# Embedding lookups, pairwise feature dot products and a three-layer MLP

A Trainium2 kernel in raw Bass, and a series of changes to it. Each change is traced through the code, then its result is given.

The kernel handles 2048 samples in eight blocks of 256, with one instruction stream per engine and explicit semaphores between them. GpSimd gathers rows for 16 features and PE transposes them in groups of four; the other 11 features (in block 0 only 7 of them, the remaining 4 being gathered too) are looked up by one-hot masks from the vector engine, multiplied on PE with tables split into `tab_hi` and `tab_lo`. The scalar engine copies both kinds of result into `samples`, PE forms the pairwise dot products per sample, and these go through `dots_dram` to be laid out as the columns of `zT`. PE then runs the three layers, for blocks 0 to 5 while later blocks are being looked up, with the scalar and vector engines applying the activations and the hi/lo splits. The sync queue issues the other loads and stores and waits on the other engines' counts, such as `mask_ready`, `dots_ps_empty` and `mlp_ps_empty`, before it reuses a buffer or sends a result.

## The inputs

The reference program's inputs, by name, type and shape:

~~~text
dense_ctx: float32 [2048, 16]
ids: int32 [2048, 27]
tbl_0: float32 [1250, 128]
tbl_1: float32 [12500, 128]
tbl_2: float32 [1000, 128]
tbl_3: float32 [1000, 128]
tbl_4: float32 [1250, 128]
tbl_5: float32 [1250, 128]
tbl_6: float32 [1000, 128]
tbl_7: float32 [1000, 128]
tbl_8: float32 [1000, 128]
tbl_9: float32 [125000, 128]
tbl_10: float32 [12500, 128]
tbl_11: float32 [12500, 128]
tbl_12: float32 [1000, 128]
tbl_13: float32 [12500, 128]
tbl_14: float32 [1250, 128]
tbl_15: float32 [12500, 128]
tbl_16: float32 [1000, 128]
tbl_17: float32 [1250, 128]
tbl_18: float32 [1250, 128]
tbl_19: float32 [1000, 128]
tbl_20: float32 [12500, 128]
tbl_21: float32 [1250, 128]
tbl_22: float32 [1000, 128]
tbl_23: float32 [12500, 128]
tbl_24: float32 [1000, 128]
tbl_25: float32 [12500, 128]
tbl_26: float32 [1000, 128]
W_top1: float32 [367, 512]
b_top1: float32 [512]
W_top2: float32 [512, 256]
b_top2: float32 [256]
W_top3: float32 [256, 1]
~~~

## The kernel

This version passes the check below.

~~~python
import concourse.bass as bass
from concourse import mybir
from contextlib import ExitStack
P = 128
BATCH, D = 2048, 128
FEATURES = 27
DENSE = 16
ONEHOT = [2, 3, 6, 7, 8, 12, 16, 19, 22, 24, 26]
GATHERED = [f for f in range(FEATURES) if f not in ONEHOT]
NG, NO = len(GATHERED), len(ONEHOT)
NO_FIRST = 7
LATE = ONEHOT[NO_FIRST:]
DMA_RING = 4096
BLK = 256
BLOCKS = BATCH // BLK
TILES = BLK // P
NT = BATCH // P
QUAD = 4
NQ = BLK // QUAD
PAD = P // QUAD
VOCAB = 1000
CHUNKS = 8
VP = VOCAB // CHUNKS
PART = 2
PARTS = CHUNKS // PART
MASK_RING = 3
IDB_RING = 4
GROUP = 4
NGR = NG // GROUP
NGR_FIRST = NGR + len(LATE) // GROUP
SLOTS = GATHERED + ONEHOT
SLOT = FEATURES + 1
RING = 5
def looked_up(b):
    return NO if b > 0 else NO_FIRST
def pairs(b):
    return (looked_up(b) + 1) // 2
def lookup(b, f):
    return f if b == 0 else NO_FIRST + NO * (b - 1) + f
def pair(b, v):
    return v if b == 0 else pairs(0) + pairs(1) * (b - 1) + v
def groups(t):
    return NGR if t >= TILES else NGR_FIRST
def group(t, g):
    return NGR_FIRST * min(t, TILES) + NGR * max(t - TILES, 0) + g
def group_slot(g):
    return GROUP * g if g < NGR else NG + NO_FIRST
UNIT_Q = 8
UNITS = NQ // UNIT_Q
UNITS_TILE = UNITS // TILES
H1, H2 = 512, 256
M1, M2 = H1 // P, H2 // P
MLP_STEPS = M1 + M2 + 1
MLP_FREED = M2 + 1
STRIDE = FEATURES + 1
KMAX = 13
I_CHUNKS = [(0, 9), (9, 18), (18, 26)]
DENSE_HALF = DENSE // 2
DENSE_AT = 9 * KMAX
FAR_AT = 8 * KMAX
BIAS_AT = FAR_AT + 13
K_ROWS = [DENSE_AT + DENSE_HALF, DENSE_AT + DENSE_HALF, BIAS_AT + 1]
PARTS_UNTIL = [6, 12, 18, 24, 29, 34, 39, NO * PARTS]
SPLIT_Z_AT, LAYER1_AT, SPLIT_H1_AT, LAYER2_AT, LAYER3_AT = 3, (3, 4, 5, 6), (5, 7), 7, 0
GROUPS_AT = {0: [0], 1: [1], 2: [2], 3: [3, 4]}
FIRST_GROUPS_AT = {1: 0, 2: 1, 3: 2, 5: 3, 6: 4}
def unit_parts(u):
    return [(k // PARTS, k % PARTS) for k in range(PARTS_UNTIL[u - 1] if u > 0 else 0, PARTS_UNTIL[u])]
def build(nc, ids_gather, ids_onehot, dense, tables, w1, b1, w2, b2, w3, y):
    f32, f32r, i32 = mybir.dt.float32, mybir.dt.float32r, mybir.dt.int32
    ALU = mybir.AluOpType
    ACT = mybir.ActivationFunctionType
    dots_dram = nc.dram_tensor("dots_dram", (BLOCKS, P, FEATURES * NQ), f32).ap()
    with ExitStack() as ctx:
        def sb(name, shape, dt):
            return ctx.enter_context(nc.sbuf_tensor(name, shape, dt))
        def pb(name, shape):
            return ctx.enter_context(nc.psum_tensor(name, shape, f32))
        def sem(name):
            return ctx.enter_context(nc.semaphore(name))
        tab_hi = sb("tab_hi", [P, NO, CHUNKS, D], f32r)
        tab_lo = sb("tab_lo", [P, NO, CHUNKS, D], f32r)
        emb = sb("emb", [P, 2, BLK * SLOT], f32)
        rows = sb("rows", [P, RING, GROUP, D], f32)
        idx = sb("idx", [P, group(NT, 0) * GROUP], i32)
        idb = sb("idb", [P, IDB_RING, BLK], i32)
        mask = sb("mask", [P, MASK_RING, PART, BLK], f32r)
        dots = sb("dots", [P, 2, FEATURES * NQ], f32)
        zT = sb("zT", [P, 3, BLK], f32)
        z_hi = sb("z_hi", [P, 3, BLK], f32r)
        z_lo = sb("z_lo", [P, 3, BLK], f32r)
        w1_hi = sb("w1_hi", [P, 3, H1], f32r)
        w1_lo = sb("w1_lo", [P, 3, H1], f32r)
        w2_hi = sb("w2_hi", [P, M1, H2], f32r)
        w2_lo = sb("w2_lo", [P, M1, H2], f32r)
        w3_sb = sb("w3_sb", [P, M2], f32)
        b2_sb = sb("b2_sb", [P, M2], f32)
        h1_hi = sb("h1_hi", [P, M1, BLK], f32r)
        h1_lo = sb("h1_lo", [P, M1, BLK], f32r)
        h2 = sb("h2", [P, M2, BLK], f32)
        ident = sb("ident", [P, P], f32)
        cmp_i = sb("cmp_i", [P, CHUNKS], i32)
        cmp = sb("cmp", [P, CHUNKS], f32)
        STAGES = 7
        staged = [emb[0:VP, 1, k * CHUNKS * D:(k + 1) * CHUNKS * D] for k in range(STAGES)]
        w1_staged = dots[:, 1, 0:3 * H1].rearrange("p (c n) -> p c n", c=3)
        w2_staged = [zT[:, c, :] for c in range(3)] + [h2[:, 0, :]]
        samples = [emb[:, k, :].rearrange("p (b s) -> p b s", s=SLOT) for k in range(2)]
        y_sb = h2[0:1, 0, :]
        tile_ps = pb("tile_ps", [P, 2, 512])
        onehot_ps = pb("onehot_ps", [P, 2, 512])
        dots_ps = pb("dots_ps", [P, 2, 512])
        mlp_ps = pb("mlp_ps", [P, 2, 512])
        idx_in = sem("idx_in")
        table_in = [sem(f"table_in{f}") for f in range(NO)]
        idb_in = [sem(f"idb_in{k}") for k in range(IDB_RING)]
        w1_in = sem("w1_in")
        weights_in = sem("weights_in")
        gathered = [sem(f"gathered{k}") for k in range(RING)]
        ident_zeroed = sem("ident_zeroed")
        ident_ready = sem("ident_ready")
        cmp_iota = sem("cmp_iota")
        cmp_ready = sem("cmp_ready")
        hi_ready = sem("hi_ready")
        lo_ready = sem("lo_ready")
        dots_ps_zero = sem("dots_ps_zero")
        mask_ready = sem("mask_ready")
        mask_used = sem("mask_used")
        tile_ps_full = sem("tile_ps_full")
        tile_ps_empty = sem("tile_ps_empty")
        onehot_ps_empty = sem("onehot_ps_empty")
        dots_ps_full = sem("dots_ps_full")
        dots_ps_empty = sem("dots_ps_empty")
        mlp_ps_full = sem("mlp_ps_full")
        mlp_ps_empty = sem("mlp_ps_empty")
        dots_out = [sem(f"dots_out{k}") for k in range(2)]
        last_out = [sem(f"last_out{q}") for q in range(TILES)]
        z_in = [sem(f"z_in{c}") for c in range(3)]
        last_z_in = [sem(f"last_z_in{c}") for c in range(3)]
        dense_in = sem("dense_in")
        z_hi_ready = sem("z_hi_ready")
        z_split = sem("z_split")
        w1_hi_ready = sem("w1_hi_ready")
        w1_lo_ready = sem("w1_lo_ready")
        w2_hi_ready = sem("w2_hi_ready")
        w2_lo_ready = sem("w2_lo_ready")
        ones_ready = sem("ones_ready")
        h1_hi_ready = sem("h1_hi_ready")
        h1_split = sem("h1_split")
        y_out = sem("y_out")
        block = ctx.enter_context(nc.Block())
        LAST = BLOCKS - 1
        @block.sync
        def _(sp):
            def load_idb(b, f):
                n = lookup(b, f)
                if n >= IDB_RING:
                    sp.wait_ge(mask_ready, PARTS * (n - IDB_RING + 1))
                sp.dma_start(idb[:, n % IDB_RING, :],
                             ids_onehot[f:f + 1, b * BLK:(b + 1) * BLK].broadcast_to([P, BLK])
                             ).then_inc(idb_in[n % IDB_RING], 16)
            def load_table(f):
                if f >= STAGES:
                    sp.wait_ge(lo_ready, f - STAGES + 1)
                for a, z in ((0, 112), (112, VP)):
                    sp.dma_start(staged[f % STAGES][a:z, :],
                                 tables[ONEHOT[f]].rearrange("(p c) d -> p (c d)", c=CHUNKS)[a:z, :]
                                 ).then_inc(table_in[f], 16)
            def load_weights():
                row = 0
                for c, rows_in in enumerate(K_ROWS[:2] + [BIAS_AT]):
                    sp.dma_start(w1_staged[0:rows_in, c, :], w1[row:row + rows_in, :]).then_inc(w1_in, 16)
                    row += rows_in
                sp.dma_start(w1_staged[BIAS_AT:BIAS_AT + 1, 2, :], b1).then_inc(w1_in, 16)
                for c in range(M1):
                    sp.dma_start(w2_staged[c], w2[c * P:(c + 1) * P, :]).then_inc(weights_in, 16)
                sp.dma_start(w3_sb[:, :], w3).then_inc(weights_in, 16)
                sp.dma_start(b2_sb[:, :], b2).then_inc(weights_in, 16)
            def load_dense(b):
                if b == 0:
                    sp.wait_ge(ones_ready, 1)
                else:
                    sp.wait_ge(z_split, 3 * b)
                sp.dma_start(zT[DENSE_AT:DENSE_AT + DENSE_HALF, 0:2, :],
                             dense[:, b * BLK:(b + 1) * BLK].rearrange("(c p) x -> p c x", c=2)
                             ).then_inc(dense_in, 16)
            def store_dots(b, at, src, ng, landed):
                for s in range(QUAD):
                    dst = bass.AP(dots_dram.tensor, b * P * FEATURES * NQ + at + s * ng,
                                  [[FEATURES * QUAD * ng, PAD], [QUAD * ng, FEATURES], [1, ng]])
                    sp.dma_start(dst, src[PAD * s:PAD * (s + 1), :].rearrange("p (j g) -> p j g", g=ng)
                                 ).then_inc(landed, 16)
            def load_z(b, at, cols, ng, arrived):
                row, first = QUAD * ng, b * P * FEATURES * NQ + at
                for c, (a, z) in enumerate(I_CHUNKS):
                    src = bass.AP(dots_dram.tensor, first + (STRIDE * a + 1) * row,
                                  [[row, KMAX], [STRIDE * row, z - a], [1, row]])
                    sp.dma_start(zT[0:(z - a) * KMAX, c, cols], src).then_inc(arrived[c], 16)
                src = bass.AP(dots_dram.tensor, first + (KMAX + 1) * row, [[STRIDE * row, 13], [1, row]])
                sp.dma_start(zT[FAR_AT:FAR_AT + 13, 2, cols], src).then_inc(arrived[2], 16)
            def store_y(b):
                sp.wait_ge(mlp_ps_empty, MLP_FREED * (b + 1))
                sp.dma_start(y[0:1, b * BLK:(b + 1) * BLK], y_sb).then_inc(y_out, 16)
            sp.dma_start(idx[:, :], ids_gather).then_inc(idx_in, 16)
            for f in range(IDB_RING):
                load_idb(0, f)
                load_table(f)
            for f in range(IDB_RING, NO_FIRST):
                load_table(f)
                load_idb(0, f)
            for f in range(NO_FIRST, NO):
                load_table(f)
                load_idb(1, f - NO_FIRST)
            load_weights()
            for b in range(BLOCKS):
                if b > 0:
                    sp.wait_ge(dots_ps_empty, UNITS * b)
                    store_dots(b - 1, 0, dots[:, (b - 1) % 2, :], NQ, dots_out[(b - 1) % 2])
                if b < LAST:
                    load_idb(b + 1, 4)
                if b > 0:
                    load_dense(b - 1)
                    sp.wait_ge(dots_out[(b - 1) % 2], 16 * QUAD * ((b - 1) // 2 + 1))
                    load_z(b - 1, 0, slice(0, BLK), NQ, z_in)
                if b < LAST:
                    load_idb(b + 1, 5)
                if b >= 2:
                    store_y(b - 2)
                if b < LAST:
                    for f in range(6, NO):
                        load_idb(b + 1, f)
                if b + 2 < BLOCKS:
                    for f in range(IDB_RING):
                        load_idb(b + 2, f)
            half = FEATURES * NQ // TILES
            for q in range(TILES):
                sp.wait_ge(dots_ps_empty, UNITS * LAST + UNITS_TILE * (q + 1))
                store_dots(LAST, q * P * half, dots[:, LAST % 2, q * half:(q + 1) * half], NQ // TILES,
                           last_out[q])
            load_dense(LAST)
            for q in range(TILES):
                sp.wait_ge(last_out[q], 16 * QUAD)
                load_z(LAST, q * P * half, slice(q * P, (q + 1) * P), NQ // TILES,
                       z_in if q == 0 else last_z_in)
            store_y(LAST - 1)
            sp.wait_ge(y_out, 16 * LAST)
            store_y(LAST)
            sp.wait_ge(y_out, 16 * BLOCKS)
        @block.gpsimd
        def _(pool):
            nc.gpsimd.iota(cmp_i[:, :], pattern=[[1, CHUNKS]], base=0, channel_multiplier=CHUNKS
                           ).then_inc(cmp_iota, 1)
            nc.gpsimd.memset(ident[:, :], 0.0).then_inc(ident_zeroed, 1)
            pool.wait_ge(ident_zeroed, 1)
            nc.gpsimd.affine_select(out=ident[:, :], in_=ident[:, :], compare_op=ALU.not_equal, fill=1.0,
                                    base=0, pattern=[[-1, P]], channel_multiplier=1).then_inc(ident_ready, 1)
            pool.wait_ge(ident_ready, 1)
            pool.wait_ge(idx_in, 16)
            for t in range(NT):
                for g in range(groups(t)):
                    n = group(t, g)
                    if n >= RING:
                        pool.wait_ge(tile_ps_full, n - RING + 1)
                    for i in range(GROUP):
                        feature, at = SLOTS[group_slot(g) + i], GROUP * n + i
                        nc.gpsimd.indirect_dma_start(
                            rows[:, n % RING, i, :], None, tables[feature][:, :],
                            bass.IndirectOffsetOnAxis(idx[:, at:at + 1], 0)
                            ).then_inc(gathered[n % RING], 16)
        @block.scalar
        def _(act):
            def split_hi(f):
                act.wait_ge(table_in[f], 32)
                nc.scalar.copy(tab_hi[0:VP, f, :, :].rearrange("p c d -> p (c d)"), staged[f % STAGES]
                               ).then_inc(hi_ready, 1)
            def empty_onehot(b, v):
                a, z = 2 * v, min(2 * v + 2, looked_up(b))
                act.wait_ge(mask_used, PARTS * lookup(b, z))
                nc.scalar.copy(samples[b % 2][:, :, NG + a:NG + z],
                               onehot_ps[:, pair(b, v) % 2, 0:(z - a) * BLK].rearrange(
                                   "p (k b) -> p b k", k=z - a)
                               ).then_inc(onehot_ps_empty, 1)
            def empty_group(t, g):
                b, q, at = t // TILES, t % TILES, group_slot(g)
                n = group(t, g)
                act.wait_ge(tile_ps_full, n + 1)
                nc.scalar.copy(samples[b % 2][:, q * P:(q + 1) * P, at:at + GROUP],
                               tile_ps[:, n % 2, :].rearrange("p (k b) -> p b k", k=GROUP)
                               ).then_inc(tile_ps_empty, 1)
            def empty_dots(b, u):
                act.wait_ge(dots_ps_full, UNITS * b + u + 1)
                if u == 0 and b == 1:
                    act.wait_ge(w1_lo_ready, 1)
                if u == 0 and b >= 2:
                    act.wait_ge(dots_out[b % 2], 16 * QUAD * (b // 2))
                if b < LAST:
                    dst = dots[:, b % 2, :].rearrange("p (j g) -> p j g", g=NQ)
                    at = u * UNIT_Q
                else:
                    q = u // UNITS_TILE
                    dst = dots[:, b % 2, :].rearrange("p (q j g) -> p q j g", q=TILES, j=FEATURES)[:, q]
                    at = u % UNITS_TILE * UNIT_Q
                nc.scalar.copy(dst[:, :, at:at + UNIT_Q],
                               dots_ps[:, u % 2, 0:UNIT_Q * FEATURES].rearrange("p (c j) -> p j c", c=UNIT_Q)
                               ).then_inc(dots_ps_empty, 1)
            def relu1(b, k):
                act.wait_ge(mlp_ps_full, MLP_STEPS * b + 2 * k + 2)
                nc.scalar.activation(h1_hi[:, 2 * k:2 * k + 2, :].rearrange("p m b -> p (m b)"),
                                     mlp_ps[:, k, :], ACT.Relu).then_inc(h1_hi_ready, 1)
            def relu2(b):
                if b > 0:
                    act.wait_ge(y_out, 16 * b)
                for m in range(M2):
                    act.wait_ge(mlp_ps_full, MLP_STEPS * b + M1 + m + 1)
                    nc.scalar.activation(h2[:, m, :], mlp_ps[:, m, 0:BLK], ACT.Relu, bias=b2_sb[:, m:m + 1]
                                         ).then_inc(mlp_ps_empty, 1)
            def empty_y(b):
                act.wait_ge(mlp_ps_full, MLP_STEPS * (b + 1))
                if b < LAST:
                    dst = y_sb.rearrange("p (g s) -> p g s", s=QUAD)
                    src = mlp_ps[0:1, 0, 0:BLK].rearrange("p (s g) -> p g s", s=QUAD)
                else:
                    dst = y_sb.rearrange("p (q g s) -> p q g s", q=TILES, s=QUAD)
                    src = mlp_ps[0:1, 0, 0:BLK].rearrange("p (q s g) -> p q g s", q=TILES, s=QUAD)
                nc.scalar.copy(dst, src).then_inc(mlp_ps_empty, 1)
            def split_w1_hi():
                act.wait_ge(w1_in, 16 * 4)
                for c in range(3):
                    moved = nc.scalar.copy(w1_hi[0:K_ROWS[c], c, :], w1_staged[0:K_ROWS[c], c, :])
                moved.then_inc(w1_hi_ready, 1)
            def split_w2_hi():
                act.wait_ge(weights_in, 16 * (M1 + 2))
                for c in range(M1):
                    moved = nc.scalar.copy(w2_hi[:, c, :], w2_staged[c])
                moved.then_inc(w2_hi_ready, 1)
            split_hi(0)
            split_hi(1)
            for f in range(NO_FIRST):
                split_hi(f + 2)
                if f % 2 == 1 or f == NO_FIRST - 1:
                    empty_onehot(0, f // 2)
                if f in FIRST_GROUPS_AT:
                    empty_group(0, FIRST_GROUPS_AT[f])
            for f in range(NO_FIRST + 2, NO):
                split_hi(f)
            for b in range(BLOCKS):
                for u in range(UNITS):
                    t = TILES * b + u // UNITS_TILE + 1
                    for g in GROUPS_AT[u % UNITS_TILE]:
                        if t < NT and g < groups(t):
                            if t == TILES and g == 0:
                                act.wait_ge(lo_ready, NO)
                            empty_group(t, g)
                    empty_dots(b, u)
                    if b < LAST:
                        for f, h in unit_parts(u):
                            if h == PARTS - 1 and (f % 2 == 1 or f == NO - 1):
                                if b == 0 and f == 1:
                                    act.wait_ge(lo_ready, NO)
                                empty_onehot(b + 1, f // 2)
                    if b == 0 and u == 4:
                        split_w1_hi()
                    if b == 0 and u == 5:
                        split_w2_hi()
                    if b > 1 and u == LAYER3_AT:
                        empty_y(b - 2)
                    if 0 < b < LAST:
                        for k in range(M1 // 2):
                            if u == LAYER1_AT[2 * k + 1]:
                                relu1(b - 1, k)
                        if u == LAYER2_AT:
                            relu2(b - 1)
            for b in (LAST - 1, LAST):
                for k in range(M1 // 2):
                    relu1(b, k)
                relu2(b)
                empty_y(b)
        @block.vector
        def _(dve):
            def masks(b, f, h):
                k = lookup(b, f)
                if h == 0:
                    dve.wait_ge(idb_in[k % IDB_RING], 16 * (k // IDB_RING + 1))
                n = PARTS * k + h
                if n >= MASK_RING:
                    dve.wait_ge(mask_used, n - MASK_RING + 1)
                for c in range(PART):
                    at = h * PART + c
                    made = nc.vector.tensor_scalar(mask[0:VP, n % MASK_RING, c, :],
                                                   idb[0:VP, k % IDB_RING, :],
                                                   cmp[0:VP, at:at + 1], None, ALU.is_equal)
                made.then_inc(mask_ready, 1)
            def split_lo(f):
                dve.wait_ge(hi_ready, f + 1)
                nc.vector.tensor_tensor(
                    tab_lo[0:VP, f, :, :].rearrange("p c d -> p (c d)"), staged[f % STAGES],
                    tab_hi[0:VP, f, :, :].rearrange("p c d -> p (c d)").bitcast(f32),
                    ALU.subtract).then_inc(lo_ready, 1)
            def split_w1_lo():
                dve.wait_ge(w1_hi_ready, 1)
                for c in range(3):
                    made = nc.vector.tensor_tensor(w1_lo[0:K_ROWS[c], c, :], w1_staged[0:K_ROWS[c], c, :],
                                                   w1_hi[0:K_ROWS[c], c, :].bitcast(f32), ALU.subtract)
                made.then_inc(w1_lo_ready, 1)
            def split_w2_lo():
                dve.wait_ge(w2_hi_ready, 1)
                for c in range(M1):
                    made = nc.vector.tensor_tensor(w2_lo[:, c, :], w2_staged[c],
                                                   w2_hi[:, c, :].bitcast(f32), ALU.subtract)
                made.then_inc(w2_lo_ready, 1)
                dve.wait_ge(w2_lo_ready, 1)
                nc.vector.memset(zT[BIAS_AT // 32 * 32:P, 2, :], 1.0).then_inc(ones_ready, 1)
            def split_z(b, c):
                if c == 0:
                    dve.wait_ge(dense_in, 16 * (b + 1))
                dve.wait_ge(z_in[c], (32 if c == 2 else 16) * (b + 1))
                if b == LAST:
                    dve.wait_ge(last_z_in[c], 32 if c == 2 else 16)
                nc.vector.tensor_copy(z_hi[0:K_ROWS[c], c, :], zT[0:K_ROWS[c], c, :]
                                      ).then_inc(z_hi_ready, 1)
                dve.wait_ge(z_hi_ready, 3 * b + c + 1)
                nc.vector.tensor_tensor(z_lo[0:K_ROWS[c], c, :], zT[0:K_ROWS[c], c, :],
                                        z_hi[0:K_ROWS[c], c, :].bitcast(f32), ALU.subtract
                                        ).then_inc(z_split, 1)
            def split_h1(b, k):
                dve.wait_ge(h1_hi_ready, M1 // 2 * b + k + 1)
                lo, hi = [x[:, 2 * k:2 * k + 2, :].rearrange("p m b -> p (m b)") for x in (h1_lo, h1_hi)]
                nc.vector.scalar_tensor_tensor(lo, mlp_ps[:, k, :], 0.0, hi.bitcast(f32), ALU.max,
                                               ALU.subtract).then_inc(h1_split, 1)
            dve.wait_ge(cmp_iota, 1)
            nc.vector.tensor_copy(cmp[:, :], cmp_i[:, :]).then_inc(cmp_ready, 1)
            nc.vector.memset(dots_ps[:, :, :], 0.0).then_inc(dots_ps_zero, 1)
            dve.wait_ge(cmp_ready, 1)
            for f in range(NO_FIRST):
                for h in range(PARTS):
                    if f == 0 and h == PARTS - 1:
                        split_lo(0)
                    if h == PARTS - 1:
                        split_lo(f + 1)
                    masks(0, f, h)
            for b in range(BLOCKS):
                for u in range(UNITS):
                    if b < LAST:
                        for i, (f, h) in enumerate(unit_parts(u)):
                            masks(b + 1, f, h)
                            if b == 0 and h == PARTS - 1 and NO_FIRST + 1 + f < NO:
                                split_lo(NO_FIRST + 1 + f)
                            if b > 0 and u == SPLIT_Z_AT and i % 2 == 1:
                                split_z(b - 1, i // 2)
                            if b > 0 and i == 1 and u in SPLIT_H1_AT:
                                split_h1(b - 1, SPLIT_H1_AT.index(u))
                    if b == 0 and u == 4:
                        split_w1_lo()
                    if b == 0 and u == 5:
                        split_w2_lo()
            for b in (LAST - 1, LAST):
                for c in range(3):
                    split_z(b, c)
                for k in range(M1 // 2):
                    split_h1(b, k)
        @block.tensor
        def _(pe):
            def onehot(b, f, h):
                n = pair(b, f // 2)
                if f % 2 == 0 and h == 0 and n >= 2:
                    pe.wait_ge(onehot_ps_empty, n - 1)
                if b == 0 and h == 0:
                    pe.wait_ge(lo_ready, f + 1)
                if b == 1 and h == 0 and f >= NO_FIRST:
                    pe.wait_ge(lo_ready, f + 1)
                out = onehot_ps[:, n % 2, f % 2 * BLK:(f % 2 + 1) * BLK]
                k = PARTS * lookup(b, f) + h
                pe.wait_ge(mask_ready, k + 1)
                for c in range(PART):
                    at = h * PART + c
                    nc.tensor.matmul(out, tab_hi[0:VP, f, at, :], mask[0:VP, k % MASK_RING, c, :],
                                     start=(at == 0), stop=False)
                    done = nc.tensor.matmul(out, tab_lo[0:VP, f, at, :], mask[0:VP, k % MASK_RING, c, :],
                                            start=False, stop=(at == CHUNKS - 1))
                done.then_inc(mask_used, 1)
            def tile_group(t, g):
                n = group(t, g)
                if n >= 2:
                    pe.wait_ge(tile_ps_empty, n - 1)
                pe.wait_ge(gathered[n % RING], 16 * GROUP * (n // RING + 1))
                for i in range(GROUP):
                    done = nc.tensor.transpose(tile_ps[:, n % 2, i * P:(i + 1) * P], rows[:, n % RING, i, :],
                                               ident[:, :])
                done.then_inc(tile_ps_full, 1)
            def dot_unit(b, u):
                n = UNITS * b + u
                if n >= 2:
                    pe.wait_ge(dots_ps_empty, n - 1)
                if u % UNITS_TILE == 0:
                    pe.wait_ge(tile_ps_empty, group(TILES * b + u // UNITS_TILE + 1, 0))
                    pe.wait_ge(onehot_ps_empty, pair(b + 1, 0))
                for i in range(UNIT_Q):
                    for s in range(QUAD):
                        sample = samples[b % 2][:, (u * UNIT_Q + i) * QUAD + s, 0:FEATURES]
                        done = nc.tensor.matmul(
                            dots_ps[PAD * s:PAD * s + FEATURES, u % 2, i * FEATURES:(i + 1) * FEATURES],
                            sample, sample, start=True, stop=True)
                done.then_inc(dots_ps_full, 1)
            def product(out, w_hi, w_lo, x_hi, x_lo, first, last):
                nc.tensor.matmul(out, w_hi, x_hi, start=first, stop=False)
                nc.tensor.matmul(out, w_lo, x_hi, start=False, stop=False)
                return nc.tensor.matmul(out, w_hi, x_lo, start=False, stop=last)
            def layer1(b, m):
                if m == 0 and b > 0:
                    pe.wait_ge(mlp_ps_empty, MLP_FREED * b)
                if m == 0 and b == 0:
                    pe.wait_ge(w1_lo_ready, 1)
                for c in range(3):
                    if m == 0:
                        pe.wait_ge(z_split, 3 * b + c + 1)
                    k, cols = K_ROWS[c], slice(m * P, (m + 1) * P)
                    done = product(mlp_ps[:, m // 2, m % 2 * BLK:(m % 2 + 1) * BLK],
                                   w1_hi[0:k, c, cols], w1_lo[0:k, c, cols],
                                   z_hi[0:k, c, :], z_lo[0:k, c, :], c == 0, c == 2)
                done.then_inc(mlp_ps_full, 1)
            def layer2(b):
                if b == 0:
                    pe.wait_ge(w2_lo_ready, 1)
                for m in range(M2):
                    for c in range(M1):
                        if m == 0 and c % 2 == 0:
                            pe.wait_ge(h1_split, M1 // 2 * b + c // 2 + 1)
                        cols = slice(m * P, (m + 1) * P)
                        done = product(mlp_ps[:, m, 0:BLK], w2_hi[:, c, cols], w2_lo[:, c, cols],
                                       h1_hi[:, c, :], h1_lo[:, c, :], c == 0, c == M1 - 1)
                    done.then_inc(mlp_ps_full, 1)
            def layer3(b):
                if b == 0:
                    pe.wait_ge(weights_in, 16 * (M1 + 2))
                for c in range(M2):
                    pe.wait_ge(mlp_ps_empty, MLP_FREED * b + c + 1)
                    done = nc.tensor.matmul(mlp_ps[0:1, 0, 0:BLK], w3_sb[:, c:c + 1], h2[:, c, :],
                                            start=(c == 0), stop=(c == M2 - 1))
                done.then_inc(mlp_ps_full, 1)
            pe.wait_ge(ident_ready, 1)
            for f in range(NO_FIRST):
                for h in range(PARTS):
                    onehot(0, f, h)
                if f in FIRST_GROUPS_AT:
                    tile_group(0, FIRST_GROUPS_AT[f])
            pe.wait_ge(dots_ps_zero, 1)
            for b in range(BLOCKS):
                for u in range(UNITS):
                    t = TILES * b + u // UNITS_TILE + 1
                    for g in GROUPS_AT[u % UNITS_TILE]:
                        if t < NT and g < groups(t):
                            tile_group(t, g)
                    dot_unit(b, u)
                    if b < LAST:
                        for f, h in unit_parts(u):
                            onehot(b + 1, f, h)
                    if b > 1 and u == LAYER3_AT:
                        layer3(b - 2)
                    if 0 < b < LAST:
                        if u in LAYER1_AT:
                            layer1(b - 1, LAYER1_AT.index(u))
                        if u == LAYER2_AT:
                            layer2(b - 1)
            for b in (LAST - 1, LAST):
                for m in range(M1):
                    layer1(b, m)
                layer2(b)
                layer3(b)
def pair_column(a, c):
    i, j = min(a, c), max(a, c)
    return j * (j - 1) // 2 + i
def layer1_rows():
    pairs = FEATURES * (FEATURES - 1) // 2
    def pair(row):
        return pair_column(SLOTS[row // FEATURES], SLOTS[row % FEATURES])
    order = []
    for c, (a, z) in enumerate(I_CHUNKS):
        order += [pair(STRIDE * i + k) for k in range(1, KMAX + 1) for i in range(a, z)]
        if c < 2:
            order += [pairs + c * DENSE_HALF + i for i in range(DENSE_HALF)]
    order += [pair(STRIDE * i + KMAX + 1) for i in range(13)]
    return order
def kernel(**inputs):
    import numpy as _np
    import concourse.bacc as _bacc
    from concourse import mybir as _mybir
    from concourse.bass_utils import run_bass_kernel_spmd as _run
    nc = _bacc.Bacc("TRN2", target_bir_lowering=False, num_devices=1,
                    dynamic_dma_scratch_size=DMA_RING)
    ids = _np.asarray(inputs["ids"])
    dense = _np.asarray(inputs["dense_ctx"])
    split = (BLOCKS - 1) * BLK
    arrays = {
        "ids_gather": _np.stack([ids[t * P:(t + 1) * P, SLOTS[group_slot(g) + i]] for t in range(NT)
                                 for g in range(groups(t)) for i in range(GROUP)], axis=1),
        "ids_onehot": ids[:, ONEHOT].T,
        "dense": _np.concatenate([
            dense[:split].reshape(BLOCKS - 1, NQ, QUAD, DENSE).transpose(3, 0, 2, 1).reshape(DENSE, -1),
            dense[split:].reshape(TILES, NQ // TILES, QUAD, DENSE).transpose(3, 0, 2, 1).reshape(DENSE, -1),
        ], axis=1),
        "w1": _np.asarray(inputs["W_top1"])[layer1_rows(), :],
        "b1": _np.asarray(inputs["b_top1"]).reshape(1, H1),
        "w2": _np.asarray(inputs["W_top2"]),
        "b2": _np.asarray(inputs["b_top2"]).reshape(M2, P).T,
        "w3": _np.asarray(inputs["W_top3"]).reshape(M2, P).T,
    }
    for f in range(FEATURES):
        arrays[f"tbl_{f}"] = _np.asarray(inputs[f"tbl_{f}"])
    arrays = {k: _np.ascontiguousarray(v) for k, v in arrays.items()}
    aps = {k: nc.dram_tensor(k, v.shape, _mybir.dt.from_np(v.dtype), kind="ExternalInput").ap()
           for k, v in arrays.items()}
    y = nc.dram_tensor("y", (1, BATCH), _mybir.dt.float32, kind="ExternalOutput").ap()
    build(nc, aps["ids_gather"], aps["ids_onehot"], aps["dense"], [aps[f"tbl_{f}"] for f in range(FEATURES)],
          aps["w1"], aps["b1"], aps["w2"], aps["b2"], aps["w3"], y)
    r = _run(nc, [arrays], core_ids=[0])
    return r.results[0]["y"].reshape(BATCH, 1)
~~~

## The check

Each version is built for the chip and then run in the instruction-level simulator with its race detector on. The run must end, and the outputs must be finite and agree with the reference within bounds. A version can fail by a data race (a PSUM bank conflict among them), a semaphore race, a deadlock, NaN or inf, wrong values, a read of memory that it has not written, or a refusal by the build. The simulator fills memory that was never written with NaN and refuses most reads of bytes that still belong to an earlier tile.

## Change 1, to the kernel above

~~~diff
--- before.py
+++ after.py
@@ -134,7 +134,7 @@
         mlp_ps_full = sem("mlp_ps_full")
         mlp_ps_empty = sem("mlp_ps_empty")
         dots_out = [sem(f"dots_out{k}") for k in range(2)]
-        last_out = [sem(f"last_out{q}") for q in range(TILES)]
+        last_out = sem("last_out")
         z_in = [sem(f"z_in{c}") for c in range(3)]
         last_z_in = [sem(f"last_z_in{c}") for c in range(3)]
         dense_in = sem("dense_in")
@@ -236,10 +236,10 @@
             for q in range(TILES):
                 sp.wait_ge(dots_ps_empty, UNITS * LAST + UNITS_TILE * (q + 1))
                 store_dots(LAST, q * P * half, dots[:, LAST % 2, q * half:(q + 1) * half], NQ // TILES,
-                           last_out[q])
+                           last_out)
             load_dense(LAST)
             for q in range(TILES):
-                sp.wait_ge(last_out[q], 16 * QUAD)
+                sp.wait_ge(last_out, 16 * QUAD * (q + 1))
                 load_z(LAST, q * P * half, slice(q * P, (q + 1) * P), NQ // TILES,
                        z_in if q == 0 else last_z_in)
             store_y(LAST - 1)
~~~

The change replaces the two per-half semaphores `last_out[q]` with one `last_out`, which all eight stores of the last block increment and on which each half waits for `16 * QUAD * (q + 1)`. Two things are to be checked: whether `last_out` at `16 * QUAD` proves that the first half's four stores have landed, and whether the second `load_z` starts only after its own half is in `dots_dram`.

The loop that calls `store_dots` runs twice, and each call issues `QUAD` = 4 transfers of 16 each onto `last_out`. The loop that waits stands after it, so all eight transfers, 128 in total, have been issued when `sp.wait_ge(last_out, 16 * QUAD * (q + 1))` first asks for 64.

The Trainium skill, page "DMA: Bandwidth & Descriptors", states that a transfer's increments come from SDMA engines that finish independently, and that transfers in flight on one semaphore can fill each other's count. Each store has an outermost size of `PAD` = 32 on both sides, so it runs on 16 engines. Eight engines done with all eight transfers give 8 * 8 = 64, while the other eight still owe their share of the first half. The count of 64 does not prove the first four stores.

At q = 1 the wait asks for 128, the sum of all eight transfers, so the second `load_z` is ordered. The wait for 64 can be met by stores of either half, a semaphore race, and on a chip the first `load_z` could read stale bytes of `dots_dram`.

Verdict: it fails with a semaphore race.

Result: the version failed with a semaphore race.

~~~text
SemaphoreRace: SP (I-362) waits for semaphore $141 last_out >= 64, which can be met by SP (I-350) (incremented it to 16), SP (I-351) (incremented it to 32), SP (I-352) (incremented it to 48), SP (I-353) (incremented it to 64) and also by SP (I-355) (incremented it to 80), SP (I-356) (incremented it to 96), SP (I-357) (incremented it to 112), SP (I-358) (incremented it to 128): on hardware the wait may pass after either.
~~~

## Change 2, to the kernel above

~~~diff
--- before.py
+++ after.py
@@ -98,6 +98,7 @@
         h1_hi = sb("h1_hi", [P, M1, BLK], f32r)
         h1_lo = sb("h1_lo", [P, M1, BLK], f32r)
         h2 = sb("h2", [P, M2, BLK], f32)
+        y_sb = sb("y_sb", [P, BLOCKS, TILES], f32)
         ident = sb("ident", [P, P], f32)
         cmp_i = sb("cmp_i", [P, CHUNKS], i32)
         cmp = sb("cmp", [P, CHUNKS], f32)
@@ -106,7 +107,6 @@
         w1_staged = dots[:, 1, 0:3 * H1].rearrange("p (c n) -> p c n", c=3)
         w2_staged = [zT[:, c, :] for c in range(3)] + [h2[:, 0, :]]
         samples = [emb[:, k, :].rearrange("p (b s) -> p b s", s=SLOT) for k in range(2)]
-        y_sb = h2[0:1, 0, :]
         tile_ps = pb("tile_ps", [P, 2, 512])
         onehot_ps = pb("onehot_ps", [P, 2, 512])
         dots_ps = pb("dots_ps", [P, 2, 512])
@@ -200,7 +200,13 @@
                 sp.dma_start(zT[FAR_AT:FAR_AT + 13, 2, cols], src).then_inc(arrived[2], 16)
             def store_y(b):
                 sp.wait_ge(mlp_ps_empty, MLP_FREED * (b + 1))
-                sp.dma_start(y[0:1, b * BLK:(b + 1) * BLK], y_sb).then_inc(y_out, 16)
+                for q in range(TILES):
+                    if b < LAST:
+                        at, into = b * BLK + QUAD // TILES * q, [[1, QUAD // TILES], [QUAD, NQ], [1, 1]]
+                    else:
+                        at, into = b * BLK + P * q, [[1, QUAD], [QUAD, NQ // TILES], [1, 1]]
+                    sp.dma_start(bass.AP(y.tensor, at, into), y_sb[:, b, q:q + 1],
+                                 allow_slow_non_contiguous=True).then_inc(y_out, 16)
             sp.dma_start(idx[:, :], ids_gather).then_inc(idx_in, 16)
             for f in range(IDB_RING):
                 load_idb(0, f)
@@ -243,9 +249,8 @@
                 load_z(LAST, q * P * half, slice(q * P, (q + 1) * P), NQ // TILES,
                        z_in if q == 0 else last_z_in)
             store_y(LAST - 1)
-            sp.wait_ge(y_out, 16 * LAST)
             store_y(LAST)
-            sp.wait_ge(y_out, 16 * BLOCKS)
+            sp.wait_ge(y_out, 16 * TILES * BLOCKS)
         @block.gpsimd
         def _(pool):
             nc.gpsimd.iota(cmp_i[:, :], pattern=[[1, CHUNKS]], base=0, channel_multiplier=CHUNKS
@@ -308,21 +313,13 @@
                 nc.scalar.activation(h1_hi[:, 2 * k:2 * k + 2, :].rearrange("p m b -> p (m b)"),
                                      mlp_ps[:, k, :], ACT.Relu).then_inc(h1_hi_ready, 1)
             def relu2(b):
-                if b > 0:
-                    act.wait_ge(y_out, 16 * b)
                 for m in range(M2):
                     act.wait_ge(mlp_ps_full, MLP_STEPS * b + M1 + m + 1)
                     nc.scalar.activation(h2[:, m, :], mlp_ps[:, m, 0:BLK], ACT.Relu, bias=b2_sb[:, m:m + 1]
                                          ).then_inc(mlp_ps_empty, 1)
             def empty_y(b):
                 act.wait_ge(mlp_ps_full, MLP_STEPS * (b + 1))
-                if b < LAST:
-                    dst = y_sb.rearrange("p (g s) -> p g s", s=QUAD)
-                    src = mlp_ps[0:1, 0, 0:BLK].rearrange("p (s g) -> p g s", s=QUAD)
-                else:
-                    dst = y_sb.rearrange("p (q g s) -> p q g s", q=TILES, s=QUAD)
-                    src = mlp_ps[0:1, 0, 0:BLK].rearrange("p (q s g) -> p q g s", q=TILES, s=QUAD)
-                nc.scalar.copy(dst, src).then_inc(mlp_ps_empty, 1)
+                nc.scalar.copy(y_sb[:, b, :], mlp_ps[:, 0, 0:TILES]).then_inc(mlp_ps_empty, 1)
             def split_w1_hi():
                 act.wait_ge(w1_in, 16 * 4)
                 for c in range(3):
@@ -532,10 +529,11 @@
             def layer3(b):
                 if b == 0:
                     pe.wait_ge(weights_in, 16 * (M1 + 2))
-                for c in range(M2):
-                    pe.wait_ge(mlp_ps_empty, MLP_FREED * b + c + 1)
-                    done = nc.tensor.matmul(mlp_ps[0:1, 0, 0:BLK], w3_sb[:, c:c + 1], h2[:, c, :],
-                                            start=(c == 0), stop=(c == M2 - 1))
+                for q in range(TILES):
+                    for c in range(M2):
+                        pe.wait_ge(mlp_ps_empty, MLP_FREED * b + c + 1)
+                        done = nc.tensor.matmul(mlp_ps[:, 0, q:q + 1], h2[:, c, q * P:(q + 1) * P],
+                                                w3_sb[:, c:c + 1], start=(c == 0), stop=(c == M2 - 1))
                 done.then_inc(mlp_ps_full, 1)
             pe.wait_ge(ident_ready, 1)
             for f in range(NO_FIRST):
~~~

The change makes `h2` the stationary operand in `layer3`, so a block's outputs lie across partitions, and stores them from a new per-block `y_sb` with two transfers per block. Two things are to be checked: whether `relu2` overwrites `h2` only after the previous block's `layer3` has read it, and whether the access pattern in `store_y` sends each partition of `y_sb` to its own sample.

PE adds 7 to `mlp_ps_full` per block: four in `layer1`, two in `layer2` and one on the last matmul of `layer3`. On its queue `layer3(b - 1)` comes before `layer1(b)`. `relu2(b)` first writes `h2` after a count of 7b + 5, and `layer3(b - 1)` brings 7b. The Trainium skill, page "TensorE: Matmul & The Clock Gate", states that matmuls complete in program order, so the four matmuls that read `h2` have ended. The stores read `y_sb`, which has a slot per block, so `h2` needs no `y_out` wait.

For `b < LAST`, column 64s + g of `zT` holds sample 4g + s. Partition p of half q is column 128q + p, so s = 2q + p // 64 and g = p % 64. The pattern `[[1, 2], [4, 64], [1, 1]]`, in numbers, from 256b + 2q reaches exactly 4g + s. In the last block column 32s + g of half q is sample 128q + 4g + s, and `[[1, 4], [4, 32], [1, 1]]` from 256b + 128q matches it. The closing wait for 16 * 2 * 8 = 256 covers every store.

Verdict: it passes the check.

Result: the version passed the check.

## Change 3, to the kernel above

~~~diff
--- before.py
+++ after.py
@@ -23,13 +23,13 @@
 VP = VOCAB // CHUNKS
 PART = 2
 PARTS = CHUNKS // PART
-MASK_RING = 3
-IDB_RING = 4
+MASK_RING = 5
+IDB_RING = 3
 GROUP = 4
 NGR = NG // GROUP
 NGR_FIRST = NGR + len(LATE) // GROUP
 SLOTS = GATHERED + ONEHOT
-SLOT = FEATURES + 1
+SLOT = FEATURES
 RING = 5
 def looked_up(b):
     return NO if b > 0 else NO_FIRST
@@ -101,7 +101,7 @@
         ident = sb("ident", [P, P], f32)
         cmp_i = sb("cmp_i", [P, CHUNKS], i32)
         cmp = sb("cmp", [P, CHUNKS], f32)
-        STAGES = 7
+        STAGES = 6
         staged = [emb[0:VP, 1, k * CHUNKS * D:(k + 1) * CHUNKS * D] for k in range(STAGES)]
         w1_staged = dots[:, 1, 0:3 * H1].rearrange("p (c n) -> p c n", c=3)
         w2_staged = [zT[:, c, :] for c in range(3)] + [h2[:, 0, :]]
@@ -210,24 +210,25 @@
                 load_idb(0, f)
             for f in range(NO_FIRST, NO):
                 load_table(f)
-                load_idb(1, f - NO_FIRST)
+                if f - NO_FIRST < IDB_RING:
+                    load_idb(1, f - NO_FIRST)
             load_weights()
             for b in range(BLOCKS):
                 if b > 0:
                     sp.wait_ge(dots_ps_empty, UNITS * b)
                     store_dots(b - 1, 0, dots[:, (b - 1) % 2, :], NQ, dots_out[(b - 1) % 2])
                 if b < LAST:
-                    load_idb(b + 1, 4)
+                    load_idb(b + 1, IDB_RING)
                 if b > 0:
                     load_dense(b - 1)
                     sp.wait_ge(dots_out[(b - 1) % 2], 16 * QUAD * ((b - 1) // 2 + 1))
                     load_z(b - 1, 0, slice(0, BLK), NQ, z_in)
                 if b < LAST:
-                    load_idb(b + 1, 5)
+                    load_idb(b + 1, IDB_RING + 1)
                 if b >= 2:
                     store_y(b - 2)
                 if b < LAST:
-                    for f in range(6, NO):
+                    for f in range(IDB_RING + 2, NO):
                         load_idb(b + 1, f)
                 if b + 2 < BLOCKS:
                     for f in range(IDB_RING):
~~~

The change sets `MASK_RING` to 5, `IDB_RING` to 3, `SLOT` to `FEATURES` and `STAGES` to 6, and writes the `load_idb` schedule in terms of `IDB_RING`. Two things are to be checked: whether the sync queue issues every `load_idb` once, in `lookup` order, without a circular wait on `mask_ready`, and whether the resized buffers fit in SBUF with every `staged` slice inside its half of `emb`.

Block 0 loads features 0 to 6. Features 0 to 2 of block 1 load beside the tables, and those of later blocks in the preceding iteration's `range(IDB_RING)`. Then come 3, 4 and 5 to 10, so each loads once in `lookup` order. Load n waits for `mask_ready` 4(n - 2), the four masks of lookup n - 3, an earlier load. Feature 4 now follows `load_dense(b - 1)`, whose `z_split` comes from the previous vector iteration, or from `ones_ready` for b = 1. Feature 5 follows `store_y(b - 2)`, released by `empty_y(b - 2)` at u = 0, while its masks start at u = 3. `load_table` 6 to 10 waits for `lo_ready` 1 to 5, from tables 0 to 4. No wait depends on a later load.

Per partition `emb` falls to 55,296 bytes, `mask` grows to 10,240 and `idb` falls to 3,072, a net gain of 1,024. All tensors take 224,368 bytes, and 228,464 with the 4,096 of `DMA_RING`, under 229,376. Six slices of 1,024 floats end at 6,144, inside the 256 * 27 = 6,912 of one half of `emb`.

Verdict: it passes the check.

Result: the version passed the check.

## Change 4, on top of change 2

~~~diff
--- before.py
+++ after.py
@@ -313,6 +313,8 @@
                 nc.scalar.activation(h1_hi[:, 2 * k:2 * k + 2, :].rearrange("p m b -> p (m b)"),
                                      mlp_ps[:, k, :], ACT.Relu).then_inc(h1_hi_ready, 1)
             def relu2(b):
+                if b > 0:
+                    act.wait_ge(y_out, 16 * b)
                 for m in range(M2):
                     act.wait_ge(mlp_ps_full, MLP_STEPS * b + M1 + m + 1)
                     nc.scalar.activation(h2[:, m, :], mlp_ps[:, m, 0:BLK], ACT.Relu, bias=b2_sb[:, m:m + 1]
~~~

The change puts back into `relu2` a wait for `y_out` to reach `16 * b`, while `store_y` issues `TILES` transfers per block. Two things are to be checked: whether `y_out` can always reach that count without the sync queue waiting on this same `relu2`, and whether `h2` is protected from an early overwrite given what that count proves and what `mlp_ps_full` orders.

In the version it starts from, each `store_y` issues `TILES` = 2 transfers, so `y_out` grows by 32 per block. `relu2(1)` asks for 16 and runs at u = 7 of iteration 2. On the sync queue `store_y(0)` belongs to that same iteration and waits for `mlp_ps_empty` 3, which `empty_y(0)` gives at u = 0. The store does not depend on `relu2(1)`, so the count is reached and no circle forms.

`relu2(b)` also waits for `mlp_ps_full` 7b + 5 before it writes `h2`. `layer3(b - 1)` brings that semaphore to 7b, and PE completes its matmuls in order, so the readers of `h2` have finished. The stores read `y_sb`, not `h2`.

The count of 16 itself names nothing. `store_y(0)` issues its q = 0 and q = 1 transfers with no wait between them, each adds 16, and either can satisfy `act.wait_ge(y_out, 16 * b)`. That is a semaphore race under the check. A chip would not be harmed, because `mlp_ps_full` alone keeps `h2` in order.

Verdict: it fails with a semaphore race.

Result: the version failed with a semaphore race.

~~~text
SemaphoreRace: Activation (I-1451) waits for semaphore $159 y_out >= 16, which can be met by SP (I-180) (incremented it to 16) and also by SP (I-181) (incremented it to 32): on hardware the wait may pass after either.
~~~

## Change 5, on top of change 2

~~~diff
--- before.py
+++ after.py
@@ -205,7 +205,7 @@
                         at, into = b * BLK + QUAD // TILES * q, [[1, QUAD // TILES], [QUAD, NQ], [1, 1]]
                     else:
                         at, into = b * BLK + P * q, [[1, QUAD], [QUAD, NQ // TILES], [1, 1]]
-                    sp.dma_start(bass.AP(y.tensor, at, into), y_sb[:, b, q:q + 1],
+                    sp.dma_start(bass.AP(y.tensor, at, into), y_sb[:, b % 2, q:q + 1],
                                  allow_slow_non_contiguous=True).then_inc(y_out, 16)
             sp.dma_start(idx[:, :], ids_gather).then_inc(idx_in, 16)
             for f in range(IDB_RING):
~~~

The change makes `store_y` read `y_sb` at index `b % 2` instead of `b`, and leaves `empty_y` as it is. Two things are to be checked: whether the wait on `mlp_ps_empty` in `store_y` orders its read after the copy that fills the slot, and whether the slot that `store_y` reads is the one that `empty_y` wrote for the same block.

`store_y(b)` first waits for `mlp_ps_empty` at `MLP_FREED * (b + 1)`, which is 3(b + 1). Each block adds two increments in `relu2` and one in `empty_y`, all from the scalar queue, so the count is complete only when the copy of `empty_y(b)` has ended. The read is ordered after the copy of its own block, and no later copy touches the slot that is read.

The copy writes `y_sb[:, b, :]`, in a tensor of 8 slots, while the transfer now reads `y_sb[:, b % 2, q:q + 1]`. For b = 0 and b = 1 the two indices agree. For b = 2 the copy fills slot 2 and the transfer reads slot 0, which still holds the outputs of block 0. For b = 7 the copy fills slot 7 and the transfer reads slot 1.

Slots 0 and 1 have been written by then, so the reads return finite numbers. Blocks 2 to 7, which are 6 * 256 = 1,536 of the 2,048 outputs, receive the results of block 0 or block 1, and `y` holds wrong values there.

Verdict: it gives wrong values.

Result: the version gave wrong values.

~~~text
output 0 (2048, 1): relative error 7.663e-01 (under 2e-2 is asked for); farthest at (1687, 0): -0.1681279093027115 for 0.2288929522037506
~~~

## Change 6, on top of change 2

~~~diff
--- before.py
+++ after.py
@@ -250,7 +250,7 @@
                        z_in if q == 0 else last_z_in)
             store_y(LAST - 1)
             store_y(LAST)
-            sp.wait_ge(y_out, 16 * TILES * BLOCKS)
+            sp.wait_ge(y_out, 16 * BLOCKS)
         @block.gpsimd
         def _(pool):
             nc.gpsimd.iota(cmp_i[:, :], pattern=[[1, CHUNKS]], base=0, channel_multiplier=CHUNKS
~~~

The change lowers the sync queue's closing wait on `y_out` from `16 * TILES * BLOCKS` to `16 * BLOCKS`. Two things are to be checked: whether every transfer to `y` is certain to have landed when the kernel ends, and whether the count of `y_out` at that wait is determined by completed stores given that `store_y` issues `TILES` transfers per block.

`store_y` issues `TILES` = 2 transfers per block, and each adds 16 to `y_out`. Eight blocks make 16 transfers and a final count of 256. The changed line asks for 16 * 8 = 128, which the transfers of blocks 0 to 3 can supply by themselves. The transfers of block 7 may still be on their way when the sync queue passes its last line, so their landing is not certain.

In the version it starts from, `store_y(b)` waits for `mlp_ps_empty` at `MLP_FREED * (b + 1)`. That count says that `empty_y(b)` has filled its slot of `y_sb`; it says nothing about earlier transfers. At the closing wait all 16 transfers have been issued, and the 16 of each one need not arrive at once, since the engines that carry it finish independently. A count of 128 does not tell which transfers, or parts of transfers, it stands for.

The wait can therefore be met by different sets of stores, which is a semaphore race. On a chip the sync queue could also reach its end with parts of `y` unwritten.

Verdict: it fails with a semaphore race.

Result: the version failed with a semaphore race.

~~~text
SemaphoreRace: SP (I-7857) waits for semaphore $159 y_out >= 128, which can be met by SP (I-180) (incremented it to 16), SP (I-181) (incremented it to 32), SP (I-217) (incremented it to 48), SP (I-218) (incremented it to 64), SP (I-254) (incremented it to 80), SP (I-255) (incremented it to 96), SP (I-291) (incremented it to 112), SP (I-292) (incremented it to 128) and also by SP (I-328) (incremented it to 144), SP (I-329) (incremented it to 160), SP (I-353) (incremented it to 176), SP (I-354) (incremented it to 192), SP (I-378) (incremented it to 208), SP (I-379) (incremented it to 224), SP (I-381) (incremented it to 240), SP (I-382) (incremented it to 256): on hardware the wait may pass after either.
~~~

## Change 7, on top of change 2

~~~diff
--- before.py
+++ after.py
@@ -249,8 +249,9 @@
                 load_z(LAST, q * P * half, slice(q * P, (q + 1) * P), NQ // TILES,
                        z_in if q == 0 else last_z_in)
             store_y(LAST - 1)
+            sp.wait_ge(y_out, 16 * LAST)
             store_y(LAST)
-            sp.wait_ge(y_out, 16 * TILES * BLOCKS)
+            sp.wait_ge(y_out, 16 * BLOCKS)
         @block.gpsimd
         def _(pool):
             nc.gpsimd.iota(cmp_i[:, :], pattern=[[1, CHUNKS]], base=0, channel_multiplier=CHUNKS
~~~

The change adds a wait for `y_out` to reach `16 * LAST` between the last two `store_y` calls and lowers the closing wait to `16 * BLOCKS`. Two things are to be checked: whether the added wait is always satisfied by transfers already issued, and whether the closing wait covers all `TILES` transfers of every block before the kernel ends.

When the sync queue comes to `sp.wait_ge(y_out, 16 * LAST)`, seven calls of `store_y` have issued 14 transfers of 16 each, which bring `y_out` to 224. The wait asks for 112, so transfers already issued always reach it. Yet 112 is the sum of seven transfers out of 14. Each call of `store_y` waits for `mlp_ps_empty`, which counts `relu2` and `empty_y` and not finished transfers, and no wait on `y_out` stands between these calls. The first seven can meet the count, and so can a set that holds later ones. That is a semaphore race at this wait. By itself it would not harm a chip, since every block has its own slot of `y_sb`.

The closing wait asks for 16 * 8 = 128, while 16 transfers bring 256. Half of them are enough to satisfy it, so it does not cover `y`, and this second fault is one that a chip could feel. It is met later, because the added wait stands before `store_y(LAST)` on the same queue.

Verdict: it fails with a semaphore race.

Result: the version failed with a semaphore race.

~~~text
SemaphoreRace: SP (I-381) waits for semaphore $159 y_out >= 112, which can be met by SP (I-180) (incremented it to 16), SP (I-181) (incremented it to 32), SP (I-217) (incremented it to 48), SP (I-218) (incremented it to 64), SP (I-254) (incremented it to 80), SP (I-255) (incremented it to 96), SP (I-291) (incremented it to 112) and also by SP (I-292) (incremented it to 128), SP (I-328) (incremented it to 144), SP (I-329) (incremented it to 160), SP (I-353) (incremented it to 176), SP (I-354) (incremented it to 192), SP (I-378) (incremented it to 208), SP (I-379) (incremented it to 224): on hardware the wait may pass after either.
~~~

## Change 8, on top of change 2

~~~diff
--- before.py
+++ after.py
@@ -319,7 +319,9 @@
                                          ).then_inc(mlp_ps_empty, 1)
             def empty_y(b):
                 act.wait_ge(mlp_ps_full, MLP_STEPS * (b + 1))
-                nc.scalar.copy(y_sb[:, b, :], mlp_ps[:, 0, 0:TILES]).then_inc(mlp_ps_empty, 1)
+                if b >= 2:
+                    act.wait_ge(y_out, 16 * (b - 1))
+                nc.scalar.copy(y_sb[:, b % 2, :], mlp_ps[:, 0, 0:TILES]).then_inc(mlp_ps_empty, 1)
             def split_w1_hi():
                 act.wait_ge(w1_in, 16 * 4)
                 for c in range(3):
~~~

The change makes `empty_y` write `y_sb` at index `b % 2` and, from block 2 on, first wait for `y_out` to reach `16 * (b - 1)`. Two things are to be checked: whether `store_y` reads the slot that `empty_y` wrote for the same block, and whether that count proves that both transfers reading a slot have finished before it is rewritten.

`empty_y(b)` now fills `y_sb[:, b % 2, :]`, while `store_y` still reads `y_sb[:, b, q:q + 1]`. For b = 0 and 1 these agree. For b = 2 the copy goes to slot 0 and the transfer would read slot 2, which this version does not fill. That is a fault, but `store_y(2)` waits for `mlp_ps_empty` 9, whose last increment is the copy of `empty_y(2)`, and that copy stands behind the new wait. The wait is met first.

`empty_y(2)` asks for `y_out` 16 * (2 - 1) = 16. The readers of slot 0 are the two transfers of `store_y(0)`, which add 32. `store_y(1)` needs only `mlp_ps_empty` 6, from `empty_y(1)`, so its two transfers can also have been issued, and the four together bring 64.

A count of 16 can come from any of these four, of block 0 or of block 1, which is a semaphore race. It does not prove that both reads of slot 0 have ended.

Verdict: it fails with a semaphore race.

Result: the version failed with a semaphore race.

~~~text
SemaphoreRace: Activation (I-1516) waits for semaphore $159 y_out >= 16, which can be met by SP (I-180) (incremented it to 16) and also by SP (I-218) (incremented it to 64): on hardware the wait may pass after either.
~~~
